# A change to a kernel

A Trainium2 kernel in raw Bass. Each change is traced through the code before it is run; then its result is given, and at the end why.

## The inputs

The reference program's inputs, by name, type and shape:

~~~text
L0_attn_x: float32 [8, 512, 128]
L0_attn_ln1_g: float32 [128]
L0_attn_ln1_b: float32 [128]
L0_attn_Wq: float32 [128, 1024]
L0_attn_Wk: float32 [128, 1024]
L0_attn_Wv: float32 [128, 1024]
L0_attn_Wo: float32 [1024, 128]
L0_attn_ln2_g: float32 [128]
L0_attn_ln2_b: float32 [128]
L0_attn_Wf1: float32 [128, 512]
L0_attn_Wf2: float32 [512, 128]
L0_ffn_gate_w: float32 [128, 8]
L0_ffn_gate_b: float32 [8]
L0_ffn_w1: float32 [8, 128, 512]
L0_ffn_b1: float32 [8, 512]
L0_ffn_w2: float32 [8, 512, 128]
L0_ffn_b2: float32 [8, 128]
~~~

## The kernel

This version passes the check below. Parts that the changes do not touch are left out, as marked.

~~~python
from contextlib import ExitStack
import concourse.bass as bass
from concourse import mybir
F32 = mybir.dt.float32
F32R = mybir.dt.float32r
BF16 = mybir.dt.bfloat16
U32 = mybir.dt.uint32
I32 = mybir.dt.int32
ALU = mybir.AluOpType
ACT = mybir.ActivationFunctionType
AX = mybir.AxisListType
P = 128
B, T, D = 8, 512, 128
CH = T // P
H, DH = 16, 64
PAIRS = H // 2
DV1 = DH + 1
NF = 4
F = NF * P
E = 8
TOKENS = B * T
EPS_LN = 1e-5
EPS_DEN = 1e-6
WIDE = 2 * P
REGION = TOKENS + WIDE
PAIR_ROWS = 2 * TOKENS
ROW = 132
TILES = 39
RING = 8
YRING = 6
EARLY = 17
DUMMY = TILES - PAIR_ROWS // WIDE
PAD_DEST = PAIR_ROWS
DUMMY_DEST = PAD_DEST + E * WIDE
WORK = 19
RESULTS = DUMMY_DEST + E * WIDE
TWO_ROWS = 2 * T * (B - 2)
SETTLED = TWO_ROWS // WIDE + E - 1
UNITS = [(b, 0, CH) for b in range(B - 2)] + [(b, c, CH // 2) for b in (B - 2, B - 1) for c in (0, CH // 2)]
TURN = list(range(10))
BY_PE = list(range(2, 10))
READ = 8
def build(nc, x_d, ln1_g, ln1_b, wq_d, wk_d, wv_d, wo_d, ln2_g, ln2_b, wf1_d, wf2_d,
          gate_w, gate_b, w1_d, b1_d, w2_d, b2_d, out_d):
    rows_d = nc.dram_tensor("routed_rows", (E * REGION + DUMMY * WIDE, ROW), F32, kind="Internal").ap()
    res_d = nc.dram_tensor("expert_results", (RESULTS, D), F32, kind="Internal").ap()
    x3_d = nc.dram_tensor("moe_input", (TOKENS, D), F32, kind="Internal").ap()
    with ExitStack() as ctx:
        def sb(name, shape, dt=F32):
            return ctx.enter_context(nc.sbuf_tensor(name, shape, dt))
        def sem(name):
            return ctx.enter_context(nc.semaphore(name))
# ... lines 53 to 64 left out
        ident = sb("ident", [P, P])
        causal = sb("causal", [P, 2, P])
        before = sb("before", [P, P], BF16)
        ones_b = sb("ones_b", [P, P], BF16)
        cols = sb("cols", [P, 4])
# ... lines 70 to 76 left out
        PARTS = [(0, 0, P), (1, 0, P), (2, 0, 512), (0, P, 1024), (1, P, 1024), (2, 512, 1024)]
        hT = [[sb(f"hT{n}_{k}", [P, T], F32R) for k in ("hi", "lo")] for n in range(2)]
# ... lines 79 to 86 left out
        def take(n, back=None):
            if back is not None:
                spot[0] = back
            a = spot[0]
            spot[0] += n
            return work[:, a:a + n]
        def chunks(ap):
            return ap.rearrange("p (c d) -> p c d", c=CH)
# ... lines 95 to 101 left out
        xln = chunks(take(T))
        xres = chunks(take(T))
        h32 = take(T)
# ... lines 105 to 120 left out
        MS = TOKENS // WIDE
        gt32 = take(E * MS).rearrange("p (e m) -> p e m", e=E)
        REST = TILES - EARLY
# ... lines 124 to 133 left out
        def per_chunk(n):
            return take(len(UNITS) * CH * n).rearrange("p (u c s) -> p u c s", u=len(UNITS), c=CH)
# ... lines 136 to 184 left out
        def ps(name, n):
            return ctx.enter_context(nc.psum_tensor(name, [P, n * 512], F32))
        bkA, bkB, bkC = (ps(n, 1)[:, :] for n in ("bank_q", "bank_k", "bank_u"))
        sc_banks = ps("banks_sc", 2)[:, :]
        o_banks = ps("banks_o", 2)[:, :]
        bkY = ps("bank_y", 1)[:, :]
        bkE, bkF = sc_banks[:, 0:512], sc_banks[:, 512:1024]
        bkG, bkH = o_banks[:, 0:512], o_banks[:, 512:1024]
        bank = [bkA, bkB, bkC, bkE, bkF, bkG, bkH, bkY]
        ld_stage = [sem(f"ld_stage{n}") for n in range(2)]
        ld_wq, ld_wk, ld_wv, ld_wo, ld_cols, ld_gate, ld_w2_b1, ld_b2 = (
            sem(n) for n in ("ld_wq", "ld_wk", "ld_wv", "ld_wo", "ld_cols", "ld_gate", "ld_w2_b1", "ld_b2"))
        ld_rest = [sem(f"ld_rest_{w}") for w in ("wq", "wk", "wv")]
        wof_hi, wof_lo = sem("wof_hi"), sem("wof_lo")
        ld_xln, ld_xres = sem("ld_xln"), sem("ld_xres")
        cst, cst_dve, whi, wlo, w1hi, w1lo = (sem(n) for n in ("cst", "cst_dve", "whi", "wlo", "w1hi", "w1lo"))
        q_mm, k_mm, v_mm, sc_mm, kt_mm, u_mm, o_mm, ot_mm, wo_mm = (
            sem(n) for n in ("q_mm", "k_mm", "v_mm", "sc_mm", "kt_mm", "u_mm", "o_mm", "ot_mm", "wo_mm"))
        q_relu, q_exp, k_relu, k_exp, v_sb, kt_sb, ot_raw, ot_hi, yT_sb = (
            sem(n) for n in ("q_relu", "q_exp", "k_relu", "k_exp", "v_sb", "kt_sb", "ot_raw", "ot_hi", "yT_sb"))
        q_phi, k_phi, a_msk, s_part, s_sb, o_den, o_sb, ot_lo = (
            sem(n) for n in ("q_phi", "k_phi", "a_msk", "s_part", "s_sb", "o_den", "o_sb", "ot_lo"))
        ln_st, ln_mv, ln_ve, ln_r, ln_x = ([sem(f"{a}{n}") for n in range(3)]
                                           for a in ("ln_st", "ln_mv", "ln_ve", "ln_r", "ln_x"))
        f1_mm, yt_mm, h2_mm, ff1_mm, ff2_mm, y2_mm, x3_mm, gate_mm, rank_mm = (
            sem(n) for n in ("f1_mm", "yt_mm", "h2_mm", "ff1_mm", "ff2_mm", "y2_mm", "x3_mm", "gate_mm", "rank_mm"))
        h32_sb, h_hi, h_lo, x1_sb, xx_sb, h232_sb, h2_hi, h2_lo, gelu_sb, g_hi, g_lo = (
            sem(n) for n in ("h32_sb", "h_hi", "h_lo", "x1_sb", "xx_sb", "h232_sb", "h2_hi", "h2_lo", "gelu_sb",
                             "g_hi", "g_lo"))
        y2_sb, s3_sb, x3T_sb, lg_sb, lg_st, ex_sb, tp, rk, cnt_sb, rt_sb, dup_sb, x3_st, sct = (
            sem(n) for n in ("y2_sb", "s3_sb", "x3T_sb", "lg_sb", "lg_st", "ex_sb", "tp", "rk", "cnt_sb", "rt_sb", "dup_sb",
                             "x3_st", "sct"))
        plan, nh_set, pads_dmy, dmy_st, pad_st = (sem(n) for n in ("plan", "nh_set", "pads_dmy", "dmy_st", "pad_st"))
        ld_xg = [sem(f"ld_xg{n}") for n in range(RING)]
        res_st = [sem(f"res_st{n}") for n in range(RING)]
        xt_mm, l1_mm, l2_mm, xt_hi, xt_lo, w1_now_hi, w1_now_lo, ht_a, ht_v, yb_sb, yw_sb = (
            sem(n) for n in ("xt_mm", "l1_mm", "l2_mm", "xt_hi", "xt_lo", "w1_now_hi", "w1_now_lo", "ht_a", "ht_v", "yb_sb", "yw_sb"))
        ld_x3 = sem("ld_x3")
        ld_z = [sem(f"ld_z{u}") for u in range(len(UNITS))]
        z_sum, c_sb, c_mm, c_st, c_mv, c_ve, c_r, c_nm, c_out = (
            sem(n) for n in ("z_sum", "c_sb", "c_mm", "c_st", "c_mv", "c_ve", "c_r", "c_nm", "c_out"))
        out_st = sem("out_st")
        LOW, HIGH = slice(0, DH), slice(DH, P)
        def by_chunk(rows):
            return rows.rearrange("(c p) d -> p c d", p=P)
        CST_ALL = 16
        PLAN_ROWS = 13
        PLAN_EARLY = PLAN_ROWS + 4
        PLAN_CLASSES = PLAN_EARLY + 5
        PLAN_PADS = PLAN_CLASSES + 2
        PLAN_DONE = PLAN_PADS + 16
        HALF = NF // 2
        TP_STEPS = 4
        RK_STEPS = 5
        def saved(g):
            return (g + 1) % PAIRS in (7, 0, 1) and g + 1 < B * PAIRS
        def saves(g):
            return sum(saved(n) for n in range(g + 1))
        def applied(u):
            return sum(UNITS[v][2] for v in TURN[:TURN.index(u) + 1])
        def unit_rows(u):
            ub, c, n = UNITS[u]
            return xc[:, ub, c:c + n, :]
        def unit_pairs(u, k):
            ub, c, n = UNITS[u]
            return z[ub][:, c:c + n, k, :]
        def unit_bank(u):
            bk = (bkB, bkY, bkF, bkC, bkE, bkA, bkH, bkG)[BY_PE.index(u)]
            n = UNITS[u][2]
            return bk[:, 0:n * P].rearrange("p (c d) -> p c d", c=n)
        def apart(eng):
            eng.wait_ge(nh_set, 1)
        block = ctx.enter_context(nc.Block())
        @block.sync
        def _(sp):
            def load_x(tile, b, done):
                sp.dma_start(tile, by_chunk(x_d[b])).then_inc(done, 16)
# ... lines 262 to 269 left out
            sp.dma_start(stage[:, 1, :].rearrange("p (t n) -> p t n", t=NF),
                         wf2_d.rearrange("(t p) n -> p t n", p=P)).then_inc(ld_stage[1], 16)
            sp.dma_start(cols[:, 2:3], ln2_g.rearrange("(p o) -> p o", o=1)).then_inc(ld_gate, 16)
            sp.dma_start(cols[:, 3:4], ln2_b.rearrange("(p o) -> p o", o=1)).then_inc(ld_gate, 16)
            sp.dma_start(gw[:], gate_w).then_inc(ld_gate, 16)
            sp.dma_start(gb[:], gate_b.partition_broadcast(P)).then_inc(ld_gate, 16)
            def load_xln(b):
                sp.wait_ge(f1_mm, b)
                load_x(xln, b, ld_xln)
            def sequence(b):
                if b > 0:
                    sp.wait_ge(xx_sb, b)
                    load_x(xres, b, ld_xres)
                if b + 2 < B:
                    load_xln(b + 2)
                if b + 2 < E:
                    sp.wait_ge(w1lo, b + 1)
                    sp.dma_start(stage[:, b % 2, :], w1_d[b + 2]).then_inc(ld_stage[b % 2], 16)
                if b > 0:
                    store_x3(b - 1)
            def store_x3(b):
                sp.wait_ge(ln_x[2], b + 1)
                sp.dma_start(by_chunk(x3_d[b * T:(b + 1) * T, :]), routed[:, :, 0, 0:D]).then_inc(x3_st, 16)
# ... lines 293 to 300 left out
            sp.dma_start(b1_cols[:, :].rearrange("p (e f) -> p e f", e=E),
                         b1_d.rearrange("e (f p) -> p e f", p=P), allow_slow_non_contiguous=True).then_inc(ld_w2_b1, 16)
            for b in range(B):
                sequence(b)
            def load_tile(t):
                n = t % RING
                at = sp.value_load(tile_r[0:1, t:t + 1], min_val=0, max_val=E * REGION + (DUMMY - 1) * WIDE)
                if t >= RING:
                    sp.wait_ge(res_st[n], 32 * (t // RING))
                sp.dma_start(xg[n], rows_d[bass.ds(at, WIDE), :].rearrange("(p k) w -> p k w", k=2)
                             ).then_inc(ld_xg[n], 16)
# ... lines 312 to 334 left out
            def load_unit(u):
                b, c, n = UNITS[u]
                at = 2 * (b * T + c * P)
                sp.dma_start(z[b][:, c:c + n, :, :], res_d[at:at + 2 * n * P, :].rearrange(
                    "(c p k) d -> p c k d", p=P, k=2)).then_inc(ld_z[u], 16)
            def store_unit(u):
                b, c, n = UNITS[u]
                sp.wait_ge(c_out, applied(u))
                sp.dma_start(out_d[b, c * P:(c + n) * P, :].rearrange("(c p) d -> p c d", p=P),
                             unit_rows(u)).then_inc(out_st, 16)
# ... lines 345 to 354 left out
        def _(pe):
            def split3(out, w, wcols, m, mcols, first=True, last=True):
                pe.matmul(out, w[0][:, wcols], m[0][:, mcols], start=first, stop=False)
                pe.matmul(out, w[1][:, wcols], m[0][:, mcols], start=False, stop=False)
                return pe.matmul(out, w[0][:, wcols], m[1][:, mcols], start=False, stop=last)
            def blk(c, n=P):
                return slice(c * n, (c + 1) * n)
            ALLT = slice(0, T)
            def turn(out, src):
                for c in range(CH):
                    mm = pe.transpose(out[:, blk(c)], src(c), ident[:, :])
                return mm
            def q_proj(par, p):
                split3(bkA[:, :], wq, blk(p), hT[par], ALLT).then_inc(q_mm, 1)
            def k_proj(par, p):
                split3(bkB[:, :], wk, blk(p), hT[par], ALLT).then_inc(k_mm, 1)
            def v_proj(par, half, c, bk=bkE):
                h, out = hT[par], bk[:, :]
                pe.matmul(out, h[0][:, blk(c)], wv[0][:, blk(half, 512)], start=True, stop=False)
                pe.matmul(out, h[1][:, blk(c)], wv[0][:, blk(half, 512)], start=False, stop=False)
                pe.matmul(out, h[0][:, blk(c)], wv[1][:, blk(half, 512)], start=False, stop=True).then_inc(v_mm, 1)
            def ordered(cols, c):
                at = cols[:, blk(c)].rearrange("p (m j) -> p m j", m=2)
                return at if c % 2 == 0 else at[:, ::-1, :]
            def front_t(b):
                for c in range(CH):
                    pe.wait_ge(ln_x[0], c + 1 if b == 0 else CH + b)
                    mm = pe.transpose(ordered(bkB, c), xln[:, c, :], ident[:, :])
                mm.then_inc(f1_mm, 1)
            def otr(g):
                pe.wait_ge(o_sb, g + 1)
                turn(bkF, lambda c: on[:, c, :]).then_inc(ot_mm, 1)
            def wo_acc(g):
                p = g % PAIRS
                pe.wait_ge(ot_lo, g + 1)
                if p == 0 and g > 0:
                    pe.wait_ge(yT_sb, g // PAIRS)
                split3(bkY[:, :], wo, blk(p), oT, ALLT, first=(p == 0), last=(p == PAIRS - 1)).then_inc(wo_mm, 1)
            def y_t(b, out):
                pe.wait_ge(yT_sb, b + 1)
                turn(out, lambda c: colT[:, blk(c)]).then_inc(yt_mm, 1)
            def h2_t(b, out):
                pe.wait_ge(ln_x[1], b + 1)
                turn(out, lambda c: x1[:, c, :]).then_inc(h2_mm, 1)
            def ffn1(b, f, out):
                if f == 0:
                    pe.wait_ge(h2_lo, b + 1)
                split3(out[:, :], wf1, blk(f), h2T, ALLT).then_inc(ff1_mm, 1)
            def ffn2(b, out):
                for f in range(NF):
                    pe.wait_ge(g_lo, b * NF + f + 1)
                    g = [gT[0][:, f, :], gT[1][:, f, :]]
                    mm = split3(out[:, :], wf2, blk(f), g, ALLT, first=(f == 0), last=(f == NF - 1))
                mm.then_inc(ff2_mm, 1)
            def y2_t(b, out):
                pe.wait_ge(y2_sb, b + 1)
                turn(out, lambda c: colT[:, blk(c)]).then_inc(y2_mm, 1)
            def x3_t(b, out):
                pe.wait_ge(ln_x[2], b + 1)
                turn(out, lambda c: routed[:, c, 0, 0:D]).then_inc(x3_mm, 1)
            def gate(b, out):
                pe.wait_ge(x3T_sb, b + 1)
                for c in range(CH):
                    mm = pe.matmul(out[:, blk(c, E)], colT[:, blk(c)], gw[:, :], start=True, stop=True)
                mm.then_inc(gate_mm, 1)
            def ranks(b, out):
                pe.wait_ge(tp, (b + 1) * TP_STEPS)
                flat = chosen[:, :, :].rearrange("p c e -> p (c e)")
                pe.matmul(out[:, 0:CH * E], before[:, :], flat, start=True, stop=False)
                for c in range(1, CH):
                    pe.matmul(out[:, c * E:CH * E], ones_b[:, :], flat[:, 0:(CH - c) * E], start=False,
                              stop=(c == CH - 1))
                for c in range(CH):
                    mm = pe.matmul(out[:, CH * E:(CH + 1) * E], ones_b[:, :], chosen[:, c, :], start=(c == 0),
                                   stop=(c == CH - 1))
                mm.then_inc(rank_mm, 1)
            HEADS = [slice(h * DH, (h + 1) * DH) for h in range(2)]
            def columns(g):
                b, p = g // PAIRS, g % PAIRS
                pe.wait_ge(kt_sb, g + 1)
                pe.wait_ge(v_sb, 2 * CH * b + (CH if p < PAIRS // 2 else 2 * CH))
                for c in range(CH - 1):
                    for h, hs in enumerate(HEADS):
                        mm = pe.matmul(bkC[hs, blk(c, DV1)], ktok[:, c, hs],
                                       va[:, c, 2 * p + h, :], start=True, stop=True)
                mm.then_inc(u_mm, 1)
                pe.wait_ge(a_msk, g + 1)
                for c in range(CH):
# ... lines 443 to 446 left out
            def across(g):
                cur = g % 2
                pe.wait_ge(s_sb, g + 1)
                for c in range(1, CH):
                    if c == 2 and g + 1 < B * PAIRS:
                        pe.wait_ge(v_sb, min(CH + g + 1, 2 * CH * B))
                    for n, rows in enumerate(HEADS):
                        for h, hs in enumerate(HEADS):
                            mm = pe.matmul((bkG, bkH)[h][rows, blk(c, DV1)], qT[cur][hs, blk(2 * c + n, DH)],
                                           state[hs, c - 1, :], start=False, stop=(c == CH - 1))
                mm.then_inc(o_mm, 1)
            def scores(g):
                def part(c, n, queries):
                    at = slice(c * P + queries.start, c * P + queries.stop)
                    for h, hs in enumerate(HEADS):
                        mm = pe.matmul((bkE, bkF)[h][HEADS[n], at], kT[g % 2][hs, blk(2 * c + n, DH)],
                                       qT[g % 2][hs, at], start=True, stop=True)
                    return mm
                for c in range(0, CH, 2):
# ... lines 466 to 468 left out
                    mm = part(c + 1, 0, LOW)
                mm.then_inc(sc_mm, 1)
            def keys_t(g):
                for c in range(CH - 1):
                    mm = pe.transpose(bkC[:, blk(c)], kT[g % 2][:, blk(c)], ident[:, :])
                mm.then_inc(kt_mm, 1)
            def a_free(g):
                pe.wait_ge(q_phi, min(g + 2, B * PAIRS))
            def b_free(g):
                pe.wait_ge(k_phi, min(g + 2, B * PAIRS))
            X, L, Y, R, S = bank[0], bank[2:4], bank[5:7], bank[1], bank[7]
            def expert(t):
                return pe.value_load(tile_e[0:1, t:t + 1], min_val=0, max_val=E - 1)
            def rows_t(t):
                n = t % RING
                if t >= 1:
                    pe.wait_ge(xt_lo, t)
                pe.wait_ge(ld_xg[n], 16 * (t // RING + 1))
                for k in range(2):
                    mm = pe.transpose(X[:, blk(k)], xg[n][:, k, 0:D], ident[:, :])
                mm.then_inc(xt_mm, 1)
            def step(b, p):
                g = b * PAIRS + p
# ... lines 492 to 509 left out
                if p == 4 and not first:
                    pe.wait_ge(gelu_sb, b * NF)
                scores(g)
                if g == 0:
# ... lines 514 to 537 left out
                if nxt:
                    if p == 3 and not last:
                        pe.wait_ge(h32_sb, b + 2)
                    b_read = {5: [(s3_sb, b)], 6: [(x3T_sb, b)]}.get(p, [])
                    for what, count in b_read:
# ... lines 543 to 551 left out
                if p == 3:
                    if not first:
                        pe.wait_ge(h232_sb, b)
                    keys_t(g)
                pe.wait_ge(a_msk, g + 1)
# ... lines 557 to 560 left out
                elif not last:
                    pe.wait_ge(h_lo, b + 2)
                    v_proj(1 - b % 2, 0, p - CH)
                if not nxt:
                    pe.wait_ge(lg_sb, B - 1)
                    rows_t(0)
                if g > 0:
                    otr(g - 1)
                if not first:
                    if p == 3:
                        a_free(g)
                        ffn1(b - 1, 0, bkA)
                        b_free(g)
                        ffn1(b - 1, 1, bkB)
                        pe.wait_ge(v_sb, CH + g + 1)
                        ffn1(b - 1, 2, bkE)
                        pe.wait_ge(ot_lo, g)
                        ffn1(b - 1, 3, bkF)
                    if p == 4:
                        a_free(g)
                        ffn2(b - 1, bkA)
                    if p == 6:
                        a_free(g)
                        gate(b - 1, bkA)
                    if p == 7 and not last:
                        pe.wait_ge(kt_sb, g + 1)
                        ranks(b - 1, bkC[:, (CH - 1) * P:CH * P])
            pe.wait_ge(cst, 2)
            for bk in (bkE, bkF):
                turn(bk, lambda c: ident[:, :])
            front_t(0)
            pe.wait_ge(cst, CST_ALL)
            pe.wait_ge(h_lo, 1)
            pe.wait_ge(wlo, 1)
            q_proj(0, 0)
            pe.wait_ge(wlo, 2)
            k_proj(0, 0)
            pe.wait_ge(wlo, 3)
            for c in range(CH - 1):
                v_proj(0, 0, c, (bkC, bkG, bkH)[c])
            for b in range(B):
                for p in range(PAIRS):
                    step(b, p)
            def layer1(t):
                pe.wait_ge(w1_now_hi, t + 1)
                pe.wait_ge(w1_now_lo, t + 1)
                pe.wait_ge(xt_lo, t + 1)
                a = xT[t % 2]
                for f in range(NF):
                    if t >= 1 and f % HALF == 0:
                        pe.wait_ge((ht_a, ht_v)[f // HALF], t)
                    out = L[f // 2][:, blk(f % 2, WIDE)]
                    split3(out, w1_now[t % 2], blk(f), a, slice(0, WIDE)).then_inc(l1_mm, 1)
            def layer2(t):
                if t >= 2:
                    pe.wait_ge(yb_sb, t - 1)
                pe.wait_ge(ht_a, t + 1)
                pe.wait_ge(ht_v, t + 1)
                for k in range(2):
                    for f in range(NF):
                        mm = pe.matmul(Y[t % 2][:, blk(k)], hTe[t % 2][:, f, blk(k)],
                                       w2[:, bass.ds(e[t] * F + f * D, D)], start=(f == 0), stop=(f == NF - 1))
                mm.then_inc(l2_mm, 1)
                if t + 1 == EARLY:
                    pe.wait_ge(plan, PLAN_DONE)
                if t + 1 < TILES:
                    e[t + 1] = expert(t + 1)
            def unit_x3(u):
                pe.matmul(unit_bank(u), ident[:, :], unit_rows(u), start=True, stop=False)
            def unit_sum(u):
                pe.wait_ge(ld_z[u], 16)
                out = unit_bank(u)
                pe.matmul(out, ident[:, :], unit_pairs(u, 0), start=False, stop=False)
                pe.matmul(out, ident[:, :], unit_pairs(u, 1), start=False, stop=True).then_inc(c_mm, 1)
            b = B - 1
            def ffn1_three():
                for f, bk in enumerate((bkF, R, S)):
                    ffn1(b, f, bk)
            def ffn1_last():
                pe.wait_ge(gelu_sb, b * NF + 1)
                ffn1(b, NF - 1, bkF)
            def x3_tail():
                pe.wait_ge(y2_sb, B)
                x3_t(b, R)
            def gate_tail():
                pe.wait_ge(s3_sb, B)
                gate(b, S)
# ... lines 648 to 678 left out
            rows_t(6)
            pe.wait_ge(gelu_sb, b * NF + 2)
            ffn2(b, R)
            layer2(4)
# ... lines 683 to 715 left out
        def _(act):
            def copy(out, src):
                return act.activation(out, src, ACT.Copy)
            def y_copy(b):
                act.wait_ge(wo_mm, PAIRS * (b + 1))
                to, at = (a.rearrange("p (c m j) -> p c m j", m=2, j=P) for a in (colT, bkY[:, :]))
                copy(to[:, :, 0, :], at[:, :, 0, :])
                to, at = (a[:, :, 1, :].rearrange("p c (m j) -> p c m j", m=2) for a in (to, at))
                copy(to, at[:, :, ::-1, :]).then_inc(yT_sb, 1)
            def front_scale(b, reuse):
                act.wait_ge(f1_mm, b + 1)
                if reuse:
                    act.wait_ge(h_lo, b)
                act.activation(h32, bkB[:, :], ACT.Identity, bias=cols[:, 1:2], scale=cols[:, 0:1]).then_inc(h32_sb, 1)
            def front_high(b, par):
                act.wait_ge(h32_sb, b + 1)
                copy(hT[par][0][:, :], h32).then_inc(h_hi, 1)
            def scale2(b, src):
                act.wait_ge(h2_mm, b + 1)
                act.activation(h232, src[:, :], ACT.Identity, bias=cols[:, 3:4], scale=cols[:, 2:3]).then_inc(h232_sb, 1)
            def h2_copy(b):
                act.wait_ge(h232_sb, b + 1)
                copy(h2T[0][:, :], h232).then_inc(h2_hi, 1)
            def gelus(b, fs, banks):
                for f in fs:
                    act.wait_ge(ff1_mm, b * NF + f + 1)
                    act.activation(g32[f], banks[f][:, :], ACT.Gelu).then_inc(gelu_sb, 1)
            def exp_table():
                act.activation(probe[:, 1:2], probe[:, 0:1], ACT.Exp)
            def y2_copy(b, src):
                act.wait_ge(ff2_mm, b + 1)
                copy(colT, src[:, :]).then_inc(y2_sb, 1)
            def x3_copy(b, src):
                act.wait_ge(x3_mm, b + 1)
                copy(colT, src[:, :]).then_inc(x3T_sb, 1)
            def gate_exp(b):
                act.wait_ge(lg_st, 2 * (b + 1))
                act.activation(pe_[:, :, :], lg[:, :, :], ACT.Exp).then_inc(ex_sb, 1)
            def ot_high(g):
                act.wait_ge(ot_mm, g + 1)
                if saved(g):
                    copy(o_raw[:, :], bkF[:, :]).then_inc(ot_raw, 1)
                    act.wait_ge(ot_raw, saves(g))
                copy(oT[0][:, :], o_raw[:, :] if saved(g) else bkF[:, :]).then_inc(ot_hi, 1)
            def ktok_copy(g):
                act.wait_ge(kt_mm, g + 1)
                copy(ktok[:, 0:CH - 1, :], bkC[:, 0:(CH - 1) * P].rearrange("p (c d) -> p c d", c=CH - 1)
                     ).then_inc(kt_sb, 1)
            def w1_high(e):
                act.wait_ge(ld_stage[e % 2], 16 * (e // 2 + 2))
                copy(w1[0][:, e * F:(e + 1) * F], stage[:, e % 2, :]).then_inc(w1hi, 1)
            def q_exps(g):
                act.wait_ge(q_mm, g + 1)
                act.activation(e_q, bkA[:, :], ACT.Relu, scale=-1.0).then_inc(q_relu, 1)
                act.wait_ge(q_relu, g + 1)
                act.activation(e_q, e_q, ACT.Exp, scale=-1.0).then_inc(q_exp, 1)
            def k_exps(g):
                act.wait_ge(k_mm, g + 1)
                act.activation(e_k, bkB[:, :], ACT.Relu, scale=-1.0).then_inc(k_relu, 1)
                act.wait_ge(k_relu, g + 1)
                act.activation(e_k, e_k, ACT.Exp, scale=-1.0).then_inc(k_exp, 1)
            def v_copy(n, half, c, bk=bkE):
                act.wait_ge(v_mm, n)
                copy(va[:, c, half * 8:(half + 1) * 8, 0:DH],
                     bk[:, :].rearrange("p (h j) -> p h j", h=8)).then_inc(v_sb, 1)
# ... lines 781 to 818 left out
                    ktok_copy(g)
                if last and p >= CH:
                    act.wait_ge(plan, PLAN_ROWS)
                    for t in (2 * (p - CH), 2 * (p - CH) + 1):
                        e[t] = expert(t)
            e = {}
            def expert(t):
                return act.value_load(tile_e[0:1, t:t + 1], min_val=0, max_val=E - 1)
            act.dma_start(cols[:, 0:1], ln1_g.rearrange("(p o) -> p o", o=1)).then_inc(ld_cols, 16)
            act.dma_start(cols[:, 1:2], ln1_b.rearrange("(p o) -> p o", o=1)).then_inc(ld_cols, 16)
            act.dma_start(w_in[2][:, 0:T], wv_d[:, 0:T]).then_inc(ld_wv, 16)
            act.dma_start(w_in[2][:, T:2 * T], wv_d[:, T:2 * T]).then_inc(ld_rest[2], 16)
            act.wait_ge(nh_set, 1)
            exp_table()
            def part_high(n):
                m, a, z_ = PARTS[n]
                copy((wq, wk, wv)[m][0][:, a:z_], w_in[m][:, a:z_]).then_inc(whi, 1)
            act.wait_ge(ld_wq, 16)
            part_high(0)
            act.wait_ge(ld_wk, 16)
            part_high(1)
            act.wait_ge(ld_wv, 16)
            part_high(2)
            act.wait_ge(ld_cols, 16 * 2)
            front_scale(0, False)
            front_high(0, 0)
            act.wait_ge(ld_rest[0], 16)
            part_high(3)
            q_exps(0)
            k_exps(0)
            act.wait_ge(ld_rest[1], 16)
            part_high(4)
            act.wait_ge(cst_dve, 1)
            v_copy(3, 0, 2, bkH)
            act.wait_ge(ld_rest[2], 16)
            part_high(5)
            v_copy(4, 0, 3, bkY)
            act.wait_ge(ld_gate, 16 * 4)
            for b in range(B):
                for p in range(PAIRS):
                    step(b, p)
            X, L, R, S = bank[0], bank[2:4], bank[1], bank[7]
            b = B - 1
            def rows_hi(t):
                if t >= 2:
                    act.wait_ge(l1_mm, NF * (t - 1))
                act.wait_ge(xt_mm, t + 1)
                copy(xT[t % 2][0][:, :], X[:, 0:WIDE]).then_inc(xt_hi, 1)
            def hidden_relu(t):
                act.wait_ge(l1_mm, NF * t + HALF)
                for f in range(HALF):
                    ins = act.activation(hTe[t % 2][:, f, :], L[0][:, f * WIDE:(f + 1) * WIDE], ACT.Relu,
                                         bias=b1_cols[:, bass.ds(e[t] * NF + f, 1)])
                ins.then_inc(ht_a, 1)
            def w1_stage(t):
                if t >= 2:
                    act.wait_ge(l1_mm, NF * (t - 1))
                copy(w1_now[t % 2][1][:, :], w1[1][:, bass.ds(e[t] * F, F)]).then_inc(w1_now_lo, 1)
                if READ <= t + 1 < TILES and t + 1 != EARLY:
                    e[t + 1] = expert(t + 1)
            def weigh(t):
                n = t % RING
                act.wait_ge(yb_sb, t + 1)
                if t >= YRING:
                    act.wait_ge(res_st[(t - YRING) % RING], 32 * ((t - YRING) // RING + 1))
                for k in range(2):
                    ins = act.activation(yw[t % YRING][:, k, :], yb[t % 2][:, k, :], ACT.Copy, scale=xg[n][:, k, D + 1:D + 2])
                ins.then_inc(yw_sb, 1)
            def h2_tail():
                scale2(b, S)
                h2_copy(b)
            def apply(u):
                rows = unit_rows(u)
                src = unit_bank(u) if u in BY_PE else rows
                act.wait_ge(c_nm, TURN.index(u) + 1)
                for c in range(UNITS[u][2]):
                    act.activation(rows[:, c, :], src[:, c, :], ACT.Identity, bias=u_nmr[:, u, c:c + 1],
                                   scale=u_rs[:, u, c:c + 1]).then_inc(c_out, 1)
            def load_x3(i):
                act.dma_start(xc[:, i, :, :], x3_d[i * T:(i + 1) * T, :].rearrange("(c p) d -> p c d", p=P)
                              ).then_inc(ld_x3, 16)
# ... lines 900 to 975 left out
        def _(dve):
            e = {}
            def expert(t):
                return dve.value_load(tile_e[0:1, t:t + 1], min_val=0, max_val=E - 1)
            def f32(ap):
                return ap.bitcast(F32)
            def low(out, whole, high):
                return dve.tensor_tensor(out, whole, f32(high), ALU.subtract)
            def ln_stats(k, src, i):
                for c in range(CH):
                    ins = dve.bn_stats(stats[k][:, c, :], src[:, c, :])
                ins.then_inc(ln_st[k], 1)
                apart(dve)
                dve.wait_ge(ln_st[k], i + 1)
                for c in range(CH):
                    ins = dve.bn_aggr(mv[k][:, c, :], stats[k][:, c, :])
                ins.then_inc(ln_mv[k], 1)
            def ln_apply(k, out, src, i, each=False):
                dve.wait_ge(ln_r[k], i + 1)
                for c in range(CH):
                    ins = dve.tensor_scalar(out(c), src[:, c, :], mv[k][:, c, 0:1], rstd[k][:, c:c + 1],
                                            ALU.subtract, ALU.mult)
                    if each or c == CH - 1:
                        ins.then_inc(ln_x[k], 1)
            def bank_chunks(bk):
                return bk[:, :].rearrange("p (c d) -> p c d", c=CH)
            def front_stats(b):
                dve.wait_ge(ld_xln, 16 * (b + 1))
                ln_stats(0, xln, b)
            def front_apply(b):
                ln_apply(0, lambda c: xln[:, c, :], xln, b, each=(b == 0))
            def front_low(b, par):
                dve.wait_ge(h_hi, b + 1)
                dve.wait_ge(h32_sb, b + 1)
                low(hT[par][1][:, :], h32, hT[par][0][:, :]).then_inc(h_lo, 1)
            def residual1(b, src):
                dve.wait_ge(yt_mm, b + 1)
                dve.wait_ge(ld_xres, 16 * (b + 1))
                dve.tensor_tensor(x1, bank_chunks(src), xres, ALU.add).then_inc(x1_sb, 1)
            def stats1(b):
                dve.wait_ge(x1_sb, b + 1)
                ln_stats(1, x1, b)
            def norm2(b):
                dve.wait_ge(xx_sb, b + 1)
                ln_apply(1, lambda c: x1[:, c, :], x1, b)
            def low2(b):
                dve.wait_ge(h2_hi, b + 1)
                dve.wait_ge(h232_sb, b + 1)
                low(h2T[1][:, :], h232, h2T[0][:, :]).then_inc(h2_lo, 1)
            def g_high(b, fs):
                for f in fs:
                    dve.wait_ge(gelu_sb, b * NF + f + 1)
                    dve.tensor_copy(gT[0][:, f, :], g32[f]).then_inc(g_hi, 1)
            def residual2(b, src):
                dve.wait_ge(y2_mm, b + 1)
                dve.tensor_tensor(xx1, bank_chunks(src), xx1, ALU.add).then_inc(s3_sb, 1)
            def stats2(b):
                dve.wait_ge(s3_sb, b + 1)
                ln_stats(2, xx1, b)
            def norm3(b):
                ln_apply(2, lambda c: routed[:, c, 0, 0:D], xx1, b)
            def logits(b, src):
                dve.wait_ge(gate_mm, b + 1)
                dve.tensor_tensor(lg[:, :, :], src[:, 0:CH * E].rearrange("p (c e) -> p c e", c=CH),
                                  gb[:, :].unsqueeze(1).broadcast_to([P, CH, E]), ALU.add
                                  ).then_inc(lg_sb, 1)
                dve.wait_ge(lg_sb, b + 1)
                dve.tensor_reduce(lmax[:, :], lg[:, :, :], AX.X, ALU.max).then_inc(lg_st, 1)
                dve.wait_ge(lg_st, 2 * b + 1)
                dve.tensor_tensor(lg[:, :, :], lg[:, :, :], lmax[:, :].unsqueeze(2).broadcast_to([P, CH, E]),
                                  ALU.subtract).then_inc(lg_st, 1)
# ... lines 1047 to 1083 left out
            def phi(out, pre, e):
                return dve.scalar_tensor_tensor(out=out, in0=pre[:, :], scalar=0.0, in1=e, op0=ALU.max, op1=ALU.add)
            def q_phis(g, gp):
                dve.wait_ge(q_exp, g + 1)
                phi(qT[gp], bkA, e_q).then_inc(q_phi, 1)
            def k_phis(g, gp):
                dve.wait_ge(k_exp, g + 1)
                phi(kT[gp], bkB, e_k).then_inc(k_phi, 1)
            def ot_low(g):
                dve.wait_ge(ot_hi, g + 1)
                low(oT[1][:, :], o_raw[:, :] if saved(g) else bkF[:, :], oT[0][:, :]).then_inc(ot_lo, 1)
            def mask(g):
                dve.wait_ge(sc_mm, g + 1)
                dve.tensor_tensor(am_all.rearrange("p (x m) s -> p x (m s)", m=2),
                                  sc_banks.rearrange("p (x s) -> p x s", s=2 * P),
                                  causal[:, :, :].rearrange("p m s -> p (m s)").unsqueeze(1).broadcast_to(
                                      [P, CH, 2 * P]), ALU.mult).then_inc(a_msk, 1)
            def normalise(g):
                dve.wait_ge(o_mm, g + 1)
                o4 = o_banks.rearrange("p (h x) -> p h x", h=2)[:, :, 0:CH * DV1].rearrange(
                    "p h (c j) -> p h c j", c=CH)
                den4 = den[:, :].rearrange("p (h c) -> p h c", h=2)
                dve.tensor_scalar(den4, o4[:, :, :, DH], EPS_DEN, None, ALU.max).then_inc(o_den, 1)
                dve.wait_ge(o_den, 2 * g + 1)
                dve.reciprocal(rden[:, :], den[:, :]).then_inc(o_den, 1)
                dve.wait_ge(o_den, 2 * g + 2)
                dve.tensor_tensor(on.rearrange("p c (h j) -> p h c j", h=2), o4[:, :, :, 0:DH],
                                  rden[:, :].rearrange("p (h c) -> p h c", h=2).unsqueeze(3).broadcast_to(
                                      [P, 2, CH, DH]), ALU.mult).then_inc(o_sb, 1)
            def states(g):
                dve.wait_ge(u_mm, g + 1)
                for c in range(CH - 1):
                    u = bkC[:, c * DV1:(c + 1) * DV1]
                    if c == 0:
                        ins = dve.tensor_copy(state[:, 0, :], u)
                    else:
                        ins = dve.tensor_tensor(state[:, c, :], u, state[:, c - 1, :], ALU.add)
                    if c < CH - 2:
                        ins.then_inc(s_part, 1)
                        dve.wait_ge(s_part, 2 * g + c + 1)
                ins.then_inc(s_sb, 1)
            def w1_low(e):
                dve.wait_ge(w1hi, e + 1)
                low(w1[1][:, e * F:(e + 1) * F], stage[:, e % 2, :], w1[0][:, e * F:(e + 1) * F]).then_inc(w1lo, 1)
            def step(b, p):
                g = b * PAIRS + p
# ... lines 1130 to 1196 left out
            def then(ins):
                planned[0] += 1
                ins.then_inc(plan, 1)
                dve.wait_ge(plan, planned[0])
            def tiles_by_expert(rows, out):
                then(dve.tensor_tensor(gt32[:, :, :], rows[:, :].unsqueeze(2).broadcast_to([P, E, MS]),
                                       m32[:, :].unsqueeze(1).broadcast_to([P, E, MS]), ALU.is_gt))
                then(dve.tensor_reduce(out, gt32[:, :, :], AX.X, ALU.add))
            def experts_of(lt, n, upto, weight):
                eb = [P, n, upto.shape[-1]]
                then(dve.tensor_tensor(lt, upto.unsqueeze(1).broadcast_to(eb),
                                       tidx[:, 0:n].unsqueeze(2).broadcast_to(eb), ALU.is_le))
                then(dve.tensor_reduce(en[:, 0:n], lt, AX.X, ALU.add))
                then(dve.tensor_tensor(lt, lt, weight.unsqueeze(1).broadcast_to(eb), ALU.mult))
            def rows_of(lt, at, n):
                then(dve.tensor_reduce(cx[:, 0:n], lt, AX.X, ALU.add))
                then(dve.tensor_tensor(cx[:, 0:n], tidx[:, 0:n], cx[:, 0:n], ALU.subtract))
                if at > 0:
                    then(dve.tensor_scalar(cx[:, 0:n], cx[:, 0:n], start[:, 0:1], float(WIDE), ALU.add, ALU.mult))
                    then(dve.tensor_scalar(second[:, 0:n], en[:, 0:n], float(E), -float(E), ALU.is_ge, ALU.mult))
                    then(dve.tensor_tensor(en[:, 0:n], en[:, 0:n], second[:, 0:n], ALU.add))
                else:
                    then(dve.tensor_scalar(cx[:, 0:n], cx[:, 0:n], float(WIDE), None, ALU.mult))
                then(dve.scalar_tensor_tensor(out=tile_r[:, at:at + n], in0=en[:, 0:n], scalar=float(REGION),
                                              in1=cx[:, 0:n], op0=ALU.mult, op1=ALU.add))
                then(dve.tensor_scalar(tile_e[:, at:at + n], en[:, 0:n], float(E - 1), None, ALU.min))
            def plan_full_tiles():
                then(dve.scalar_tensor_tensor(out=cnt6[:, :], in0=iota_e[:, :], scalar=-float(REGION), in1=base[:, :],
                                              op0=ALU.mult, op1=ALU.add))
                then(dve.tensor_scalar(cnt[:, :], cnt6[:, :], -float(WIDE - 1), None, ALU.add))
                tiles_by_expert(cnt, nt[:, :])
                then(dve.tensor_tensor_scan(ntc[:, :], one_e[:, 0:E], nt[:, :], 0.0, ALU.mult, ALU.add))
            def plan_experts():
                experts_of(le, EARLY, ntc[:, :], nt[:, :])
            def plan_rows():
                rows_of(le, 0, EARLY)
                assert planned[0] == PLAN_ROWS
            def plan_bounds():
                then(dve.tensor_tensor(low_c[:, :], ntc[:, :], nt[:, :], ALU.subtract))
                then(dve.tensor_scalar(low_c[:, :], low_c[:, :], float(EARLY), None, ALU.min))
                then(dve.tensor_scalar(high_c[:, :], ntc[:, :], float(EARLY), None, ALU.min))
                then(dve.tensor_tensor(start[:, 0:E], high_c[:, :], low_c[:, :], ALU.subtract))
                assert planned[0] == PLAN_EARLY
            def plan_classes():
                tiles_by_expert(cnt6, start[:, E:2 * E])
                then(dve.tensor_tensor(nt2[:, 0:E], start[:, E:2 * E], start[:, 0:E], ALU.subtract))
                then(dve.tensor_tensor(step2[:, 0:E], start[:, E:2 * E], start[:, 0:E], ALU.subtract))
                then(dve.tensor_tensor(step2[:, :], start[:, 1:2 * E + 1], start[:, 0:2 * E], ALU.subtract))
                assert planned[0] == PLAN_CLASSES
            def plan_counts():
                then(dve.scalar_tensor_tensor(out=cnt[:, :], in0=iota_e[:, :], scalar=-float(REGION), in1=base[:, :],
                                              op0=ALU.mult, op1=ALU.add))
                tiles_by_expert(cnt, nt[:, :])
                then(dve.tensor_tensor(nt2[:, E:2 * E], nt[:, :], start[:, E:2 * E], ALU.subtract))
                then(dve.tensor_tensor_scan(ntc2[:, :], one_e[:, :], nt2[:, :], 0.0, ALU.mult, ALU.add))
                then(dve.tensor_tensor(step2[:, :], nt2[:, :], step2[:, :], ALU.subtract))
            def fill_padding():
                then(dve.tensor_copy(pads[:, :, :, D].bitcast(U32), padf[:, 0:E, :]))
            def plan_padding():
                then(dve.tensor_scalar(padi[:, :], base[:, :], pcol[:, 0:1], None, ALU.add))
                assert planned[0] == PLAN_PADS, planned
            dve.memset(start[:, 2 * E:2 * E + 1], 0.0)
            dve.memset(probe[:, :], 0.0)
            dve.memset(neg_half[:, :], -0.5).then_inc(nh_set, 1)
            dve.memset(den[:, :], 1.0).then_inc(cnt_sb, 1)
            dve.memset(va[:, :, :, DH:DV1], 1.0).then_inc(cst_dve, 1)
            def part_low(n):
                m, a, z_ = PARTS[n]
                dve.wait_ge(whi, n + 1)
                w = (wq, wk, wv)[m]
                low(w[1][:, a:z_], w_in[m][:, a:z_], w[0][:, a:z_]).then_inc(wlo, 1)
            def v_first(c, bk):
                dve.wait_ge(v_mm, c + 1)
                dve.tensor_copy(va[:, c, 0:8, 0:DH], bk[:, :].rearrange("p (h j) -> p h j", h=8)).then_inc(v_sb, 1)
            front_stats(0)
            front_apply(0)
            for n in range(3):
                part_low(n)
            front_low(0, 0)
            part_low(3)
            dve.wait_ge(cst, CST_ALL)
            dve.tensor_scalar(base[:, :], iota_e[:, :], float(REGION), None, ALU.mult)
            q_phis(0, 0)
            v_first(0, bkC)
            k_phis(0, 0)
            v_first(1, bkG)
            part_low(4)
            part_low(5)
            dve.wait_ge(dmy_st, 16)
            for b in range(B):
                for p in range(PAIRS):
                    step(b, p)
            X, L, Y, R, S = bank[0], bank[2:4], bank[5:7], bank[1], bank[7]
            b = B - 1
            def rows_lo(t):
                dve.wait_ge(xt_hi, t + 1)
                low(xT[t % 2][1][:, :], X[:, 0:WIDE], xT[t % 2][0][:, :]).then_inc(xt_lo, 1)
            def w1_stage(t):
                if t >= 2:
                    dve.wait_ge(l1_mm, NF * (t - 1))
                dve.tensor_copy(w1_now[t % 2][0][:, :], w1[0][:, bass.ds(e[t] * F, F)]).then_inc(w1_now_hi, 1)
                if READ <= t + 1 < TILES and t + 1 != EARLY:
                    e[t + 1] = expert(t + 1)
            def hidden_relu(t):
                dve.wait_ge(l1_mm, NF * (t + 1))
                for f in range(HALF, NF):
                    ins = dve.tensor_scalar(hTe[t % 2][:, f, :], L[1][:, (f - HALF) * WIDE:(f - HALF + 1) * WIDE],
                                            b1_cols[:, bass.ds(e[t] * NF + f, 1)], 0.0, ALU.add, ALU.max)
                ins.then_inc(ht_v, 1)
            def bias2(t):
                if t >= 2:
                    dve.wait_ge(yw_sb, t - 1)
                dve.wait_ge(l2_mm, t + 1)
                dve.tensor_tensor(yb[t % 2], Y[t % 2][:, 0:2 * D].rearrange("p (k d) -> p k d", k=2),
                                  b2_rows[:, bass.ds(e[t] * D, D)].unsqueeze(1).broadcast_to([P, 2, D]), ALU.add
                                  ).then_inc(yb_sb, 1)
            def residual1_tail():
                residual1(b, R)
                stats1(b)
            def g_parts(f):
                dve.wait_ge(gelu_sb, b * NF + f + 1)
                dve.tensor_copy(gT[0][:, f, :], g32[f]).then_inc(g_hi, 1)
                dve.wait_ge(g_hi, b * NF + f + 1)
                low(gT[1][:, f, :], g32[f], gT[0][:, f, :]).then_inc(g_lo, 1)
            def residual2_tail():
                residual2(b, S)
                stats2(b)
            def unit_first(u):
                dve.wait_ge(ld_z[u], 16)
                dve.tensor_tensor(unit_rows(u), unit_rows(u), unit_pairs(u, 0), ALU.add).then_inc(z_sum, 1)
            def unit_second(u, nth):
                dve.wait_ge(z_sum, nth)
                dve.tensor_tensor(unit_rows(u), unit_rows(u), unit_pairs(u, 1), ALU.add).then_inc(c_sb, 1)
                dve.wait_ge(c_sb, nth)
# ... lines 1331 to 1433 left out
        def _(pool):
            def count(v):
                return v if isinstance(v, int) else pool.snap(pool.to_reg(v))
            def rstds(k, i):
                nth = count(i + 1)
                apart(pool)
                pool.wait_ge(ln_mv[k], nth)
                pool.tensor_scalar(ve[k][:, :], mv[k][:, :, 1], EPS_LN, 1.0, ALU.add, ALU.mult).then_inc(ln_ve[k], 1)
                apart(pool)
                pool.wait_ge(ln_ve[k], nth)
                pool.tensor_tensor(rstd[k][:, :], ve[k][:, :], neg_half[:, :], ALU.pow).then_inc(ln_r[k], 1)
            def twice(b):
                nth = count(b + 1)
                apart(pool)
                pool.wait_ge(x1_sb, nth)
                pool.tensor_tensor(xx1, x1, xres, ALU.add).then_inc(xx_sb, 1)
            def duplicate(b):
                nth = count(b + 1)
                apart(pool)
                pool.wait_ge(ln_x[2], nth)
                pool.tensor_copy(routed[:, :, 1, 0:D], routed[:, :, 0, 0:D]).then_inc(dup_sb, 1)
            def g_low(b, fs):
                for f in fs:
                    pool.wait_ge(g_hi, b * NF + f + 1)
                    pool.tensor_tensor(gT[1][:, f, :], g32[f], gT[0][:, f, :].bitcast(F32), ALU.subtract
                                       ).then_inc(g_lo, 1)
            def scatter_chunk(b, c):
                if c == 0:
                    apart(pool)
                    pool.wait_ge(rt_sb, b + 1)
                    pool.wait_ge(dup_sb, b + 1)
                for k in range(2):
                    pool.indirect_dma_start(rows_d, bass.IndirectOffsetOnAxis(slot[:, k, c:c + 1], 0),
                                            routed[:, c, k, :], None).then_inc(sct, 16)
            def routed_free(b):
                pool.wait_ge(sct, 2 * CH * 16 * b)
                pool.wait_ge(x3_st, 16 * b)
            pool.wait_ge(nh_set, 1)
            n = [0]
            def then(ins, wait=True):
                n[0] += 1
                ins.then_inc(cst, 1)
                if wait:
                    pool.wait_ge(cst, n[0])
# ... lines 1478 to 1508 left out
            def split_rest(n, w, src):
                pool.tensor_copy(w[0][:, :], src).then_inc(wof_hi, 1)
                pool.wait_ge(wof_hi, n + 1)
                pool.tensor_tensor(w[1][:, :], src, w[0][:, :].bitcast(F32), ALU.subtract).then_inc(wof_lo, 1)
# ... lines 1513 to 1517 left out
                def paced(c):
                    if b > 1:
                        pool.wait_ge(sc_mm, b * PAIRS + c + 1)
                        scatter_chunk(b - 2, c)
# ... lines 1522 to 1542 left out
            def store(t):
                n = t % RING
                apart(pool)
                pool.wait_ge(yw_sb, t + 1)
                for k in range(2):
                    pool.indirect_dma_start(res_d, bass.IndirectOffsetOnAxis(xg[n][:, k, D:D + 1].bitcast(U32), 0),
                                            yw[t % YRING][:, k, :], None).then_inc(res_st[n], 16)
            b = B - 1
            def scatter_two(bs, c):
                scatter_chunk(bs, c)
                scatter_chunk(bs, c + 1)
            def unit_scale(u):
                n, nth = UNITS[u][2], TURN.index(u) + 1
                apart(pool)
                pool.wait_ge(c_ve, nth)
                pool.tensor_tensor(u_rs[:, u, 0:n], u_ve[:, u, 0:n], neg_half[:, 0:n], ALU.pow).then_inc(c_r, 1)
                pool.wait_ge(c_r, nth)
                pool.tensor_tensor(u_nmr[:, u, 0:n], u_nm[:, u, 0:n], u_rs[:, u, 0:n], ALU.mult).then_inc(c_nm, 1)
# ... lines 1561 to 1584 left out
_INS = ["L0_attn_x", "L0_attn_ln1_g", "L0_attn_ln1_b", "L0_attn_Wq", "L0_attn_Wk", "L0_attn_Wv", "L0_attn_Wo",
        "L0_attn_ln2_g", "L0_attn_ln2_b", "L0_attn_Wf1", "L0_attn_Wf2", "L0_ffn_gate_w", "L0_ffn_gate_b",
        "L0_ffn_w1", "L0_ffn_b1", "L0_ffn_w2", "L0_ffn_b2"]
def kernel(**inputs):
# ... lines 1589 to 1593 left out
    for name in _INS:
        a = np.ascontiguousarray(inputs[name])
        arrays[f"in_{name}"] = a
        args.append(nc.dram_tensor(f"in_{name}", a.shape, mybir.dt.from_np(a.dtype), kind="ExternalInput").ap())
    args.append(nc.dram_tensor("out", (B, T, D), F32, kind="ExternalOutput").ap())
# ... lines 1599 to 1602 left out
~~~

## The check

Each version is built for the chip and then run in the instruction-level simulator with its race detector on. The run must end, and the outputs must be finite and agree with the reference within bounds. A version can fail by a data race, a semaphore race, a deadlock, NaN or inf, wrong values, a read of memory that it has not written, or a refusal by the build. The simulator fills memory that was never written with NaN and refuses most reads of bytes that still belong to an earlier tile.

## Change 1, to the kernel above

~~~diff
--- before.py
+++ after.py
@@ -206,10 +206,10 @@
             sem(n) for n in ("q_phi", "k_phi", "a_msk", "s_part", "s_sb", "o_den", "o_sb", "ot_lo"))
         ln_st, ln_mv, ln_ve, ln_r, ln_x = ([sem(f"{a}{n}") for n in range(3)]
                                            for a in ("ln_st", "ln_mv", "ln_ve", "ln_r", "ln_x"))
-        f1_mm, yt_mm, h2_mm, ff1_mm, ff2_mm, y2_mm, x3_mm, gate_mm, rank_mm = (
-            sem(n) for n in ("f1_mm", "yt_mm", "h2_mm", "ff1_mm", "ff2_mm", "y2_mm", "x3_mm", "gate_mm", "rank_mm"))
-        h32_sb, h_hi, h_lo, x1_sb, xx_sb, h232_sb, h2_hi, h2_lo, gelu_sb, g_hi, g_lo = (
-            sem(n) for n in ("h32_sb", "h_hi", "h_lo", "x1_sb", "xx_sb", "h232_sb", "h2_hi", "h2_lo", "gelu_sb",
+        f1_mm, f1_first, yt_mm, h2_mm, ff1_mm, ff2_mm, y2_mm, x3_mm, gate_mm, rank_mm = (
+            sem(n) for n in ("f1_mm", "f1_first", "yt_mm", "h2_mm", "ff1_mm", "ff2_mm", "y2_mm", "x3_mm", "gate_mm", "rank_mm"))
+        h32_sb, h32_first, h_hi, hi_first, h_lo, x1_sb, xx_sb, h232_sb, h2_hi, h2_lo, gelu_sb, g_hi, g_lo = (
+            sem(n) for n in ("h32_sb", "h32_first", "h_hi", "hi_first", "h_lo", "x1_sb", "xx_sb", "h232_sb", "h2_hi", "h2_lo", "gelu_sb",
                              "g_hi", "g_lo"))
         y2_sb, s3_sb, x3T_sb, lg_sb, lg_st, ex_sb, tp, rk, cnt_sb, rt_sb, dup_sb, x3_st, sct = (
             sem(n) for n in ("y2_sb", "s3_sb", "x3T_sb", "lg_sb", "lg_st", "ex_sb", "tp", "rk", "cnt_sb", "rt_sb", "dup_sb",
@@ -379,7 +379,9 @@
             def front_t(b):
                 for c in range(CH):
                     pe.wait_ge(ln_x[0], c + 1 if b == 0 else CH + b)
-                    mm = pe.transpose(ordered(bkB, c), xln[:, c, :], ident[:, :])
+                    mm = pe.transpose(ordered(bkG if b == 0 and c >= CH // 2 else bkB, c), xln[:, c, :], ident[:, :])
+                    if b == 0 and c == CH // 2 - 1:
+                        mm.then_inc(f1_first, 1)
                 mm.then_inc(f1_mm, 1)
             def otr(g):
                 pe.wait_ge(o_sb, g + 1)
@@ -588,7 +590,12 @@
             pe.wait_ge(cst, 2)
             for bk in (bkE, bkF):
                 turn(bk, lambda c: ident[:, :])
+            def warm_up(n):
+                for _ in range(n):
+                    pe.matmul(bkY[:, 0:P], ident[:, :], ident[:, :], start=True, stop=True)
+            warm_up(7)
             front_t(0)
+            warm_up(5)
             pe.wait_ge(cst, CST_ALL)
             pe.wait_ge(h_lo, 1)
             pe.wait_ge(wlo, 1)
@@ -840,8 +847,17 @@
             act.wait_ge(ld_wv, 16)
             part_high(2)
             act.wait_ge(ld_cols, 16 * 2)
-            front_scale(0, False)
-            front_high(0, 0)
+            half = [slice(0, T // 2), slice(T // 2, T)]
+            act.wait_ge(f1_first, 1)
+            act.activation(h32[:, half[0]], bkB[:, half[0]], ACT.Identity, bias=cols[:, 1:2], scale=cols[:, 0:1]
+                           ).then_inc(h32_first, 1)
+            act.wait_ge(h32_first, 1)
+            copy(hT[0][0][:, half[0]], h32[:, half[0]]).then_inc(hi_first, 1)
+            act.wait_ge(f1_mm, 1)
+            act.activation(h32[:, half[1]], bkG[:, half[1]], ACT.Identity, bias=cols[:, 1:2], scale=cols[:, 0:1]
+                           ).then_inc(h32_sb, 1)
+            act.wait_ge(h32_sb, 1)
+            copy(hT[0][0][:, half[1]], h32[:, half[1]]).then_inc(h_hi, 1)
             act.wait_ge(ld_rest[0], 16)
             part_high(3)
             q_exps(0)
@@ -1272,7 +1288,11 @@
             front_apply(0)
             for n in range(3):
                 part_low(n)
-            front_low(0, 0)
+            half = [slice(0, T // 2), slice(T // 2, T)]
+            dve.wait_ge(hi_first, 1)
+            low(hT[0][1][:, half[0]], h32[:, half[0]], hT[0][0][:, half[0]])
+            dve.wait_ge(h_hi, 1)
+            low(hT[0][1][:, half[1]], h32[:, half[1]], hT[0][0][:, half[1]]).then_inc(h_lo, 1)
             part_low(3)
             dve.wait_ge(cst, CST_ALL)
             dve.tensor_scalar(base[:, :], iota_e[:, :], float(REGION), None, ALU.mult)
~~~

### Trace

**Step 1. The hunks in order.**
- Semaphores: `f1_first`, `h32_first` and `hi_first` are added.
- `front_t`: at b = 0, chunks 2 and 3 go to `bkG` instead of `bkB`; the chunk 1 transpose increments `f1_first`.
- PE prologue: `warm_up(7)` before and `warm_up(5)` after `front_t(0)`, into `bkY[:, 0:P]`, reading `ident`.
- ACT prologue: `front_scale(0, False)` and `front_high(0, 0)` become two halves of `h32` and `hT[0][0]`, split at column 256.
- DVE prologue: `front_low(0, 0)` becomes two `low` calls; only the second increments `h_lo`. The explicit `h32_sb` wait is gone.

**Step 2. Names and semaphore space.** The tuples match their strings: ten names in the first, thirteen in the second. Counting printed semaphores: 2+8+3+2+2+6+9+9+8+15 = 64, then 9+11+13+5+8+8+11+1+10+9+1 = 86, so 150 before and 153 after. The Trainium skill's overview gives 256 per NeuronCore. Lines 53 to 64 are left out, but the printed total stays below the 256 on the core, of which some are reserved. `half` is a new local in the ACT and DVE bodies; the printed helper `v_copy(n, half, c, ...)` takes it as its own parameter, so nothing is shadowed wrongly there.

**Step 3. `front_t(0)` by hand.** c = 0 waits `ln_x[0]` ≥ 1 and writes `bkB[:, 0:128]`. c = 1 waits for 2, writes `bkB[:, 128:256]` with the two 64-column halves reversed, and increments `f1_first` to 1. c = 2 waits for 3; the bank is `bkG`, and `ordered` slices `blk(2)`, so the columns are 256:384. c = 3 writes `bkG[:, 384:512]` and increments `f1_mm` to 1. For b ≥ 1 the conditional gives `bkB` for every chunk and the new increment, of `f1_first`, does not fire. No instruction carries two increments, since the c = 1 and c = 3 transposes are different objects.

Does ACT read the columns actually written? `bkB[:, half[0]]` is 0:256 and `bkG[:, half[1]]` is 256:512. These are exactly the written ranges; the unwritten half of each bank is not read. Column positions in `h32` are unchanged, so the values keep the old layout.

**Step 4. Does `f1_first` cover chunk 0 as well?** Its increment sits on chunk 1. The TensorE page says matmuls start and complete in program order, and a transpose is a matmul, so chunk 0 has landed. The same argument covers chunks 2 and 3 under `f1_mm`.

**Step 5. Is there a bank collision during the overlap?** After `f1_first`, ACT reads `bkB` while PE writes `bkG`. After `f1_mm`, ACT reads `bkG` while PE runs five matmuls into `bkY`. The psum page's rule concerns one bank and quadrant; the banks here differ. `bkG` is half of the two-bank `o_banks` tensor, but `normalise(0)`, its DVE reader, waits for `o_mm` ≥ 1, far later. The earlier `turn` calls fill `bkE` and `bkF` only.

**Step 6. Reuse of `bkG`.** The prologue runs `v_proj(0, 0, c, (bkC, bkG, bkH)[c])`, so c = 1 overwrites `bkG`. What orders that after ACT's new read? PE first executes `pe.wait_ge(h_lo, 1)`. `h_lo` comes from DVE's second `low`, issued after `dve.wait_ge(h_hi, 1)`; `h_hi` comes from the ACT copy issued after `act.wait_ge(h32_sb, 1)`; and `h32_sb` is incremented by the activation that reads `bkG`. The chain is complete. `k_proj(0, 0)` overwriting `bkB` is behind the same wait, and the first-half read precedes it through `h32_first`, `hi_first` and DVE. `v_first(1, bkG)` waits for `v_mm` ≥ 2, so it sees the projection.

**Step 7. The warm-up matmuls.** `ident` is fp32 [128, 128] in SBUF for both operands, and the output is 128 fp32 columns, inside one bank. `ident` is readable here because the `turn` calls after the same `pe.wait_ge(cst, 2)` already use it. Could leftover data or written-bits in `bkY` leak? The reader `v_copy(4, 0, 3, bkY)` waits for `v_mm` ≥ 4, so it needs the fourth `v_proj`, whose first matmul has `start=True`. That call lies in a left-out part of `step`; the `v_proj` body fixes its flags. `wo_acc` uses `first=(p == 0)`, so it clears too. Twelve PE writes to one bank from full 128-row tiles are held by queue order, and no other printed engine touches `bkY` before `v_mm` reaches 4.

**Step 8. ACT's two halves.** Activation 1 writes `h32[:, 0:256]` and sets `h32_first` to 1; ACT waits on it before `copy` reads that half, so the same-engine read-after-write has its semaphore. The copy sets `hi_first`. Activation 2 writes the disjoint columns 256:512 and sets `h32_sb` to 1; the wait precedes the second copy, which sets `h_hi` to 1. The totals of `h32_sb` and `h_hi` are 1 each, as `front_scale(0)` and `front_high(0)` left them, so `front_high(1)` still waits for 2. `cols` is still guarded by `ld_cols` ≥ 32.

Does writing half of `h32` earlier expose an alias? The only work no longer ahead of it is chunks 2 and 3: their normalisation and transposes, which use `xln` and PSUM. `xln`, `xres` and `h32` are successive `take(T)` ranges, so none overlaps.

**Step 9. DVE's two halves.** Does dropping `h32_sb` leave the read of `h32` unordered? `low` on 0:256 waits for `hi_first`; that copy was issued after ACT saw `h32_first`, so both `h32` and `hT[0][0]` are written. The second half goes through `h_hi`, which follows `h32_sb`. `ot_low` relies on the same shape of chain: it waits for `ot_hi` alone and reads `o_raw`, whose write ACT waited for through `ot_raw`.

The first `low` has no increment. Is it complete when `h_lo` becomes 1? The VectorE queue is strict FIFO by the psum page, and that page's DRAIN account in the vector skill has the next op start only once the pipe empties; a consumer of the first half on PE therefore sits behind both.

Correction to that last sentence: the Vector page also says an instruction that is not held may start earlier. Both `low` calls start in quadrant 0 and stream through the same in-order pipe, so the second, of equal length, still finishes later. `ln_stats` likewise signals four ops with the last one's increment.

**Step 10. Later reuse and progress.** `front_scale(b, True)` for b = 1 waits for `h_lo` ≥ 1, so it rewrites `h32` after both `low` reads. `load_xln(1)`, if called, waits for `f1_mm` ≥ 1, after all four transposes read `xln`.

For a cycle: PE needs `ln_x[0]`, which DVE gives in `front_apply(0)` before its new waits. ACT needs `f1_first` only after three `part_high` calls, which DVE's `part_low(0..2)` need. DVE then needs `hi_first`, which ACT gives after PE's transposes. PE waits for `h_lo` only after them. No edge points back. Each new semaphore has one increment and one waited value, 1, and no printed line clears any.

**Step 11. Weighing.** The change splits the first front into halves and keeps every cumulative count. The riskiest new access is ACT's read of `bkG` before `v_proj(0, 0, 1, bkG)` overwrites it; `pe.wait_ge(h_lo, 1)` closes it. The residue is in the left-out parts of `step`, which the change does not alter. The forecast is that the version passes.

Verdict before the run: it passes the check (chance of passing: 94 in 100).

### Result

The version passed the check. It also gave the right result on a Trainium2 chip.

## Why change 1 passed

A near version failed with a data race:

~~~text
PsumBankConflict: PSUM bank conflict (core 0): Activation READ(bank_k) and the earlier PE WRITE(bank_k) both use PSUM bank 1, partitions 0-31, and nothing orders them: the earlier instruction is PE instruction #19 and engine Activation is only synchronized with PE instructions through #17.
Prior Instruction I-890 :  PE Matmult wait:S[ln_x0]>=4 out=[dt.float32@bank_k_set+448:[[512, 128], [-64, 2], [1, 64]]] in=[dt.float32@ident_set:[[128, 128], [1, 128]], dt.float32@work_set+5504:[[9728, 128], [1, 128]]] start_tensor_calc=True stop_tensor_calc=True is_transpose=True tile_size=(128, 128) tile_position=(0, 0)  update:S[f1_mm]++1
[cut]
~~~

From that version to this one:

~~~diff
--- before.py
+++ after.py
@@ -380,5 +380,5 @@
                 for c in range(CH):
                     pe.wait_ge(ln_x[0], c + 1 if b == 0 else CH + b)
-                    mm = pe.transpose(ordered(bkB, c), xln[:, c, :], ident[:, :])
+                    mm = pe.transpose(ordered(bkG if b == 0 and c >= CH // 2 else bkB, c), xln[:, c, :], ident[:, :])
                     if b == 0 and c == CH // 2 - 1:
                         mm.then_inc(f1_first, 1)
@@ -855,5 +855,5 @@
             copy(hT[0][0][:, half[0]], h32[:, half[0]]).then_inc(hi_first, 1)
             act.wait_ge(f1_mm, 1)
-            act.activation(h32[:, half[1]], bkB[:, half[1]], ACT.Identity, bias=cols[:, 1:2], scale=cols[:, 0:1]
+            act.activation(h32[:, half[1]], bkG[:, half[1]], ACT.Identity, bias=cols[:, 1:2], scale=cols[:, 0:1]
                            ).then_inc(h32_sb, 1)
             act.wait_ge(h32_sb, 1)
~~~

The weak point is the early read. ACT now scales chunks 0 and 1 as soon as `act.wait_ge(f1_first, 1)` is met, while PE may still be transposing chunks 2 and 3.

The rule is on the psum skill page: two engines may not access one PSUM bank in the same quadrant at the same time, even at disjoint columns. The message applies the same rule.

This version sends the later chunks elsewhere with `ordered(bkG if b == 0 and c >= CH // 2 else bkB, c)`, so ACT reads `bkB` while PE writes `bkG`. The second read, `bkG[:, half[1]]`, comes after `act.wait_ge(f1_mm, 1)`, which chunk 3 increments.

The near version transposed all four chunks into `bkB`. Its message names ACT's READ(bank_k) against the PE write that waits `S[ln_x0]>=4` and updates `f1_mm`: chunk 3. ACT was synchronized only through PE #17 and the write is #19. #17 is likely chunk 1, whose transpose carries `f1_first`. ACT's columns 0 to 255 and chunk 3's 384 to 511 are disjoint, yet they share bank 1.

Reuse of `bkG` by `v_proj(0, 0, 1, bkG)` stays behind `pe.wait_ge(h_lo, 1)`. That value follows `h_hi`, `h32_sb` and the read itself.

The trace in hindsight. Step 5 decided it: the overlapping accesses fall in different banks, which is what the near version lacked. Step 11 ranked the later reuse of `bkG` as riskiest; step 6 closes that too.

Step 5 is false in "`normalise(0)`, its DVE reader, waits for `o_mm` ≥ 1, far later": `v_first(1, bkG)` is an earlier DVE reader, at `v_mm` ≥ 2. Step 6 orders it.

The recount of 150 printed semaphores, 153 after, holds. Step 7's fourth `v_proj` call and step 10's `front_scale` and `load_xln` calls for b = 1 rest on left-out lines. The pass settles for the simulator that these and the unsignalled first `low` are ordered; the chip run gave the right result once.

To carry over. When a wait is split so that a reader of a PSUM bank starts before the producer has finished its remaining pieces, check that those pieces go to another bank; disjoint columns of one bank in the same quadrant are not enough.
